# A change to a kernel

A Trainium2 kernel in Tile for eight cores. Each change is traced through the code before it is run; then its result is given, and at the end why.

## The inputs

From the reference program:

~~~python
kernel_name = 'mk_perceiver_d1_seqx_r4_670a15'
~~~

The reference program's inputs, by name, type and shape, before any split over the cores:

~~~text
x: bfloat16 [4, 256, 256]
ctx_1024: bfloat16 [4, 4096, 256]
L0_xattn_w1_w: bfloat16 [256, 256]
L0_xattn_w1_b: bfloat16 [256]
L0_xattn_w2_w: bfloat16 [256, 512]
L0_xattn_w2_b: bfloat16 [256]
L0_attn_q_w: bfloat16 [256, 256]
L0_attn_q_b: bfloat16 [256]
L0_attn_k_w: bfloat16 [256, 256]
L0_attn_k_b: bfloat16 [256]
L0_attn_v_w: bfloat16 [256, 256]
L0_attn_v_b: bfloat16 [256]
L0_attn_o_w: bfloat16 [256, 256]
L0_attn_o_b: bfloat16 [256]
L0_ffn_gate_w: bfloat16 [8, 256]
L0_ffn_wg: bfloat16 [8, 1024, 256]
L0_ffn_wu: bfloat16 [8, 1024, 256]
L0_ffn_wd: bfloat16 [8, 256, 1024]
~~~

## The kernel

This version passes the check below.

~~~python
import ml_dtypes
import numpy as np
from concourse import bass, mybir
from concourse.replica_groups import get_hbm_peer
BF = mybir.dt.bfloat16
F32 = mybir.dt.float32
I32 = mybir.dt.int32
ACTF = mybir.ActivationFunctionType
OP = mybir.AluOpType
AX = mybir.AxisListType
GROUPS = [list(range(8))]
NEG = -1.0e30
CAP = 64
def input_shard_spec():
    pair = ("core_a", "core_b")
    return {
        "x": (pair, None, None),
        "ctx_1024": (pair, "hbm", None),
    }
def kernel(tc, ins, outs):
    nc = tc.nc
    PE = nc.tensor
    V = nc.vector
    A = nc.scalar
    G = nc.gpsimd
    ident_np = np.eye(128, dtype=np.float32)
    tri_np = np.triu(np.ones((128, 128), np.float32), 1)
    iota_np = np.tile(np.arange(1, 129, dtype=np.float32)[None, :], (128, 1))
    parity = (np.arange(128) // 16) % 2
    par_np = np.stack([1 - parity, parity], axis=1).astype(np.float32)
    const_np = np.concatenate([ident_np, tri_np, iota_np, par_np], axis=1).astype(ml_dtypes.bfloat16)
    q = np.arange(128) % 64
    blk = np.arange(128) // 64
    k = np.arange(128)
    ok = (k[None, :] >= q[:, None]) & (k[None, :] <= q[:, None] + 64)
    first = ok & ((blk[:, None] == 1) | (k[None, :] >= 64))
    mask_np = np.where(np.stack([first, ok]), 0.0, NEG).astype(ml_dtypes.bfloat16)
    const_d = nc.inline_tensor(const_np, name="const_tab")
    mask_d = nc.inline_tensor(mask_np, name="mask_tab")
    with (
        tc.tile_pool(name="sb", bufs=1) as sb,
        tc.tile_pool(name="wk", bufs=2) as wk,
        tc.tile_pool(name="pS", bufs=2, space=bass.MemoryType.PSUM) as pS,
        tc.tile_pool(name="pT", bufs=4, space=bass.MemoryType.PSUM) as pT,
    ):
        def T(shape, dt, name):
            return sb.tile(shape, dt, name=name)
        def ps2(name="s"):
            return pS.tile([128, 1024], F32, name=name, tag="s")
        def ps(name="m"):
            return pT.tile([128, 512], F32, name=name, tag="t")
        def pt(name="t"):
            return pT.tile([128, 512], F32, name=name, tag="t")[:].bitcast(BF)
        A.preload_act_table_set("natural_log_exp_and_others")
        pid = nc.sync.partition_id()
        half = pid % 2
        cst = T([128, 386], BF, "cst")
        x_bf = T([128, 2, 256], BF, "x_bf")
        ctx = T([128, 16, 256], BF, "ctx")
        w1T = T([128, 2, 256], BF, "w1T")
        ctxT = T([128, 2, 2048], BF, "ctxT")
        w2T = T([128, 4, 256], BF, "w2T")
        wT = {nm: T([128, 2, 256], BF, "wT_" + nm) for nm in ("q", "k", "v", "o")}
        wgT = T([128, 2, 1024], BF, "wgT")
        wuT = T([128, 2, 1024], BF, "wuT")
        wdT = T([128, 8, 256], BF, "wdT")
        mask = T([128, 128], BF, "mask")
        wsrc = {nm: ins[f"L0_ffn_{nm}"] for nm in ("wg", "wu", "wd")}
        xin = ins["x"][0]
        csrc = ins["ctx_1024"][0]
        A.dma_start(out=cst[:], in_=const_d[:, :])
        nc.sync.dma_start(out=x_bf[:, 0, :], in_=xin[bass.ds(half * 128, 128), :])
        nc.sync.dma_start(out=x_bf[:, 1, :], in_=xin[bass.ds(128 - half * 128, 128), :])
        nc.sync.dma_start_transpose(out=w1T[:], in_=ins["L0_xattn_w1_w"][:, :])
        for i in range(4):
            nc.sync.dma_start_transpose(out=ctxT[:, :, 512 * i : 512 * i + 512], in_=csrc[512 * i : 512 * i + 512, :])
        cnat = csrc.rearrange("(n p) d -> p n d", p=128)
        for i in range(2):
            nc.sync.dma_start(out=ctx[:, 8 * i : 8 * i + 8, :], in_=cnat[:, 8 * i : 8 * i + 8, :])
        nc.sync.dma_start_transpose(out=w2T[:], in_=ins["L0_xattn_w2_w"][:, :])
        nc.sync.dma_start(out=mask[:], in_=mask_d[bass.ds(half, 1), :, :].rearrange("a p k -> (a p) k"))
        for nm in ("q", "k", "v", "o"):
            nc.sync.dma_start_transpose(out=wT[nm][:], in_=ins[f"L0_attn_{nm}_w"][:, :])
        for nm, dst in (("wg", wgT), ("wu", wuT), ("wd", wdT)):
            nc.sync.dma_start_transpose(out=dst[:], in_=wsrc[nm][bass.ds(pid, 1), :, :].rearrange("a r c -> (a r) c"))
        b1r = T([2, 128], BF, "b1r")
        G.dma_start(out=b1r[:], in_=ins["L0_xattn_w1_b"].rearrange("(n p) -> n p", p=128))
        def expert_view(nm, e):
            return wsrc[nm][bass.ds(e, 1), :, :].rearrange("a (n p) d -> p (a n) d", p=128)
        brow = T([6, 128], BF, "brow")
        b2r = T([1, 256], BF, "b2r")
        obr = T([1, 256], BF, "obr")
        gaten = T([8, 256], BF, "gaten")
        G.dma_start(out=b2r[:], in_=ins["L0_xattn_w2_b"].rearrange("(a n) -> a n", a=1))
        for r, nm in ((0, "v"), (2, "q"), (4, "k")):
            G.dma_start(out=brow[r : r + 2, :], in_=ins[f"L0_attn_{nm}_b"].rearrange("(n p) -> n p", p=128))
        G.dma_start(out=obr[:], in_=ins["L0_attn_o_b"].rearrange("(a n) -> a n", a=1))
        G.dma_start(out=gaten[:], in_=ins["L0_ffn_gate_w"][:, :])
        ident = cst[:, 0:128]
        tri = cst[:, 128:256]
        iota = cst[:, 256:384]
        ones = T([128, 128], BF, "ones")
        V.memset(ones[:], 1.0)
        one = ones[0:1, :]
        zero = T([128, 512], BF, "zero")
        V.memset(zero[:], 0.0)
        epsb = T([128, 1], F32, "epsb")
        V.memset(epsb[:], 1e-5)
        def tr(dst, src):
            PE.transpose(dst, src, ident[0 : src.shape[0], 0 : src.shape[0]])
        def warm(n, pool=ps):
            p = pool("warm")
            for _ in range(n):
                PE.matmul(p[:, 0:512], lhsT=zero[:, 0:128], rhs=zero[:], start=True, stop=True)
        def rstd(src, nm):
            st = wk.tile([128, 6], F32, name="st" + nm)
            mv = wk.tile([128, 2], F32, name="mv" + nm)
            rs = wk.tile([128, 1], F32, name="rs" + nm)
            V.bn_stats(out=st[:], in_=src)
            V.bn_aggr(out=mv[:], in_=st[:])
            A.activation(rs[:], mv[:, 1:2], ACTF.Ln, bias=epsb[:, 0:1])
            A.activation(rs[:], rs[:], ACTF.Exp, scale=-0.5)
            return mv, rs
        def layernorm(src, dst, nm):
            mv, rs = rstd(src, nm)
            V.tensor_scalar(dst, src, mv[:, 0:1], rs[:, 0:1], OP.subtract, OP.mult)
        h1 = T([128, 2, 256], BF, "h1")
        b1c = T([128, 2], F32, "b1c")
        h1T = T([128, 2, 256], BF, "h1T")
        bfT = T([128, 2, 256], BF, "bfT")
        negm = T([128, 2, 2], F32, "negm")
        ssum = T([128, 2, 2, 2], F32, "ssum")
        negM = T([128, 2], F32, "negM")
        av = T([128, 2, 2], F32, "av")
        cv = T([128, 2, 2], F32, "cv")
        stot = T([128, 2], F32, "stot")
        rtot = T([128, 2], F32, "rtot")
        lse = T([128, 2], F32, "lse")
        zA = T([128, 130], F32, "zA")
        zB = T([128, 128], F32, "zB")
        rA = T([128, 130], F32, "rA")
        rB = T([128, 128], F32, "rB")
        zs = {1: zA[:].bitcast(BF)[:, 0:256], 0: zB[:].bitcast(BF)}
        zr = {0: rA[:].bitcast(BF)[:, 0:256], 1: rB[:].bitcast(BF)}
        units = [(1, 0), (1, 1), (0, 0), (0, 1)]
        cps, sps, pr, ptp, prT, ozp, oTt, z0 = {}, {}, {}, {}, {}, {}, {}, {}
        def s_mm(u):
            t, kh = units[u]
            sps[u] = ps2()
            for c in range(2):
                for dc in range(2):
                    k0 = 1024 * kh + 512 * c
                    PE.matmul(sps[u][:, 512 * c : 512 * c + 512], lhsT=bfT[:, dc, t * 128 : t * 128 + 128], rhs=ctxT[:, dc, k0 : k0 + 512], start=dc == 0, stop=dc == 1)
        def s_max(u):
            t, kh = units[u]
            V.tensor_reduce(negm[:, t, kh : kh + 1], sps[u][:], AX.X, OP.max, negate=True)
        def s_exp(u, c):
            t, kh = units[u]
            if c == 0:
                pr[u] = wk.tile([128, 8, 128], BF, name="pr")
            A.activation(
                pr[u][:, 4 * c : 4 * c + 4, :].rearrange("p a b -> p (a b)"), sps[u][:, 512 * c : 512 * c + 512], ACTF.Exp,
                bias=negm[:, t, kh : kh + 1], accum_out=ssum[:, t, kh, c : c + 1],
            )
        def stats_max(t):
            V.tensor_tensor(negM[:, t : t + 1], negm[:, t, 0:1], negm[:, t, 1:2], OP.min)
            A.activation(av[:, t, :], negm[:, t, :], ACTF.Exp, bias=negM[:, t : t + 1], scale=-1.0)
        def stats_sum(t):
            V.tensor_mul(ssum[:, t], av[:, t, :].unsqueeze(2).to_broadcast([128, 2, 2]), ssum[:, t])
            V.tensor_reduce(stot[:, t : t + 1], ssum[:, t].rearrange("p a b -> p (a b)"), AX.X, OP.add)
        def stats_end(t):
            A.activation(lse[:, 1 - t : 2 - t], stot[:, t : t + 1], ACTF.Ln)
            V.reciprocal(rtot[:, t : t + 1], stot[:, t : t + 1])
            V.tensor_scalar_mul(cv[:, t, :], av[:, t, :], rtot[:, t : t + 1])
            V.tensor_sub(zA[:, 129 - t : 130 - t], lse[:, 1 - t : 2 - t], negM[:, t : t + 1])
        def pt_mm(u, c):
            if c == 0:
                ptp[u] = pt("pp")
                prT[u] = wk.tile([128, 8, 128], BF, name="prT")
            for j in range(4 * c, 4 * c + 4):
                tr(ptp[u][:, j * 128 : j * 128 + 128], pr[u][:, j, :])
        def pt_cp(u, c, op):
            op(prT[u][:, 4 * c : 4 * c + 4, :].rearrange("p a b -> p (a b)"), ptp[u][:, 512 * c : 512 * c + 512])
        def o_mm(u):
            t, kh = units[u]
            ozp[u] = ps("oz")
            for dc in range(2):
                for j in range(8):
                    PE.matmul(ozp[u][:, dc * 128 : dc * 128 + 128], lhsT=ctx[:, 8 * kh + j, dc * 128 : dc * 128 + 128], rhs=prT[u][:, j, :], start=j == 0, stop=j == 7)
            oTt[u] = wk.tile([128, 2, 128], BF, name="oT")
        def o_cp(u):
            A.copy(oTt[u][:].rearrange("p a b -> p (a b)"), ozp[u][:, 0:256])
        def z_mm(u):
            for dc in range(2):
                PE.matmul(ozp[u][:, 256:512], lhsT=oTt[u][:, dc, :], rhs=w2T[:, 2 + dc, :], start=dc == 0, stop=dc == 1)
        def z_out(u):
            t, kh = units[u]
            if kh == 0:
                z0[t] = wk.tile([128, 256], F32, name="z0")
                A.mul(z0[t][:], ozp[u][:, 256:512], cv[:, t, 0:1])
            else:
                V.scalar_tensor_tensor(zs[t], ozp[u][:, 256:512], cv[:, t, 1:2], z0[t][:], OP.mult, OP.add)
        def send(dst, src, stream):
            with tc.collective(replica_groups=GROUPS, shared_outs=[dst[:]], sems=1, stream=stream) as cc:
                (recv,) = cc.sems
                for arm in tc.SwitchCoreId(engines=[mybir.EngineType.Pool], n=128):
                    peer = get_hbm_peer(arm.pa)
                    cc.remote_dma(
                        dst[:], src[:], remote_sem=recv, pid=peer.peer_pid,
                        routing_id=peer.peer_routing_id, dma_engine_mask=peer.peer_dma_mask,
                    )
                cc.wait_inc(recv, 16, acquire=[dst[:]])
        gT = T([128, 2, 8], BF, "gT")
        pm = T([128, 2], F32, "pm")
        bcol = T([128, 6], F32, "bcol")
        bvb = T([128, 2], BF, "bvb")
        bqm = T([128, 2], F32, "bqm")
        obr2 = T([1, 256], BF, "obr2")
        cb = T([128, 2], F32, "cb")
        wp = T([128, 2], F32, "wp")
        wo = T([128, 2], F32, "wo")
        dg = T([128, 3, 128], BF, "dg")
        x1 = T([128, 2, 256], BF, "x1")
        h2 = T([128, 2, 256], BF, "h2")
        h2T = T([128, 2, 192], BF, "h2T")
        QT = T([128, 2, 2, 128], BF, "QT")
        KT = T([128, 2, 192], BF, "KT")
        Va = T([128, 2, 16, 32], BF, "Va")
        G.memset(Va[:], 1.0)
        nm4 = T([128, 4, 4], BF, "nm4")
        Pw = T([128, 4, 4, 128], BF, "Pw")
        PwT = T([128, 16, 128], BF, "PwT")
        rec = T([128, 16, 1], F32, "rec")
        att = T([128, 16, 16], BF, "att")
        attT = T([128, 2, 128], BF, "attT")
        x2 = T([128, 256], BF, "x2")
        x2T = T([128, 2, 128], BF, "x2T")
        h3 = T([128, 256], BF, "h3")
        top = T([128, 8], F32, "top")
        sel = T([128, 8], BF, "sel")
        pos = T([128, 8], F32, "pos")
        S0 = T([128, 8, CAP], BF, "S0")
        nv1 = T([128, 1], F32, "nv1")
        ew = T([128, 8], F32, "ew")
        den = T([128, 1], F32, "den")
        wgt = T([128, 8], F32, "wgt")
        wov = T([128, 8], F32, "wov")
        cntf = T([1, 1], F32, "cntf")
        cnti = T([1, 1], I32, "cnti")
        W0 = T([128, 4, 8, 16], BF, "W0")
        W0T = T([128, 4, 128], BF, "W0T")
        xs = T([128, 8, 2, CAP], BF, "xs")
        xe = T([128, 8, 2, CAP], BF, "xe")
        gsum = T([8, 1], F32, "gsum")
        gcen = T([8, 256], BF, "gcen")
        gscr = T([8, 256], BF, "gscr")
        def expert_part(k, raw, dst, ops, p=None, halves=(0, 1)):
            if p is None:
                p = pt("ep")
            src, out, m = raw[k // 2], dst[k // 2], k % 2
            for i in [4 * h + n for h in halves for n in range(4)]:
                if k < 4:
                    tr(p[:, i * 128 : i * 128 + 128], src[:, i, m * 128 : m * 128 + 128])
                else:
                    tr(p[:, i * 128 : i * 128 + 128], src[:, i % 2, (4 * m + i // 2) * 128 : (4 * m + i // 2) * 128 + 128])
            for h in halves:
                view = out[:, m, 512 * h : 512 * h + 512] if k < 4 else out[:, 4 * m + 2 * h : 4 * m + 2 * h + 2, :].rearrange("p a b -> p (a b)")
                ops[h](view, p[:, 512 * h : 512 * h + 512])
        basep = {}
        def make_base(t):
            basep[t] = ps("bs")
            PE.matmul(basep[t][:, 0:256], lhsT=one, rhs=b2r[:], start=True, stop=False)
            PE.matmul(basep[t][:, 0:256], lhsT=ident, rhs=x_bf[:, t, :], start=False, stop=False)
            for dc in range(2):
                PE.matmul(basep[t][:, 0:256], lhsT=h1T[:, dc, t * 128 : t * 128 + 128], rhs=w2T[:, dc, :], start=False, stop=False)
        DV, AC = V.tensor_copy, A.copy
        eng = mybir.EngineType
        with tc.manual_schedule(engines={eng.PE, eng.Activation, eng.DVE}):
            G.tensor_scalar(pm[:], cst[:, 384:386], 0.25, None, OP.mult)
            warm(6, ps2)
            ln = {t: rstd(x_bf[:, t, :], f"a{t}") for t in (1, 0)}
            for t in (1, 0):
                V.tensor_scalar(h1[:, t, :], x_bf[:, t, :], ln[t][0][:, 0:1], ln[t][1][:, 0:1], OP.subtract, OP.mult)
            hp, bp = {}, {}
            def bf_tr(t):
                hp[t] = pt("hp")
                for dc in range(2):
                    tr(hp[t][:, dc * 128 : dc * 128 + 128], h1[:, t, dc * 128 : dc * 128 + 128])
            def bf_cp(t):
                DV(h1T[:, :, t * 128 : t * 128 + 128], hp[t][:, 0:256].rearrange("p (a b) -> p a b", a=2))
            def bf_mm(t, p):
                bp[t] = p
                for kc in range(2):
                    for dc in range(2):
                        PE.matmul(p[:, kc * 128 : kc * 128 + 128], lhsT=w1T[:, dc, kc * 128 : kc * 128 + 128], rhs=h1T[:, dc, t * 128 : t * 128 + 128], start=dc == 0, stop=dc == 1)
            def bf_out(t):
                for kc in range(2):
                    V.tensor_scalar(bfT[:, kc, t * 128 : t * 128 + 128], bp[t][:, kc * 128 : kc * 128 + 128], b1c[:, kc : kc + 1], 1.0 / 16.0, OP.add, OP.mult)
            bf_tr(1)
            tr(hp[1][:, 512:514], b1r[:])
            bf_cp(1)
            DV(b1c[:], hp[1][:, 512:514])
            bf_mm(1, ps2("bp"))
            bf_tr(0)
            bf_out(1)
            s_mm(0)
            bf_cp(0)
            s_max(0)
            bf_mm(0, ps("bp"))
            s_mm(1)
            s_exp(0, 0)
            s_exp(0, 1)
            bf_out(0)
            s_max(1)
            pt_mm(0, 0)
            pt_mm(0, 1)
            pt_cp(0, 0, DV)
            pt_cp(0, 1, DV)
            s_exp(1, 0)
            s_mm(2)
            s_exp(1, 1)
            s_max(2)
            o_mm(0)
            stats_max(1)
            o_cp(0)
            pt_mm(1, 0)
            pt_mm(1, 1)
            pt_cp(1, 0, DV)
            pt_cp(1, 1, DV)
            s_mm(3)
            s_exp(2, 0)
            s_exp(2, 1)
            stats_sum(1)
            s_max(3)
            z_mm(0)
            o_mm(1)
            stats_end(1)
            o_cp(1)
            pt_mm(2, 0)
            pt_mm(2, 1)
            pt_cp(2, 0, DV)
            pt_cp(2, 1, DV)
            s_exp(3, 0)
            s_exp(3, 1)
            z_out(0)
            z_mm(1)
            stats_max(0)
            z_out(1)
            btp = pt()
            tr(btp[:, 0:6], brow[:])
            A.copy(bcol[:], btp[:, 0:6])
            A.copy(bvb[:], btp[:, 0:2])
            A.activation(gscr[:], gaten[:], ACTF.Copy, scale=-1.0 / 256.0, accum_out=gsum[:])
            G.tensor_scalar(gcen[:], gaten[:], gsum[:, 0:1], None, OP.add)
            o_mm(2)
            o_cp(2)
            pt_mm(3, 0)
            pt_mm(3, 1)
            pt_cp(3, 0, DV)
            stats_sum(0)
            pt_cp(3, 1, DV)
            stats_end(0)
            send(rA, zA, "pairA")
            z_mm(2)
            z_out(2)
            make_base(0)
            o_mm(3)
            V.tensor_scalar_mul(bqm[:], pm[:], bcol[:, 3:4])
            make_base(1)
            qwp = pt("gp")
            for dc in range(2):
                tr(qwp[:, dc * 8 : 8 + dc * 8], gcen[:, dc * 128 : dc * 128 + 128])
            for t in range(2):
                V.tensor_sub(cb[:, t : t + 1], zA[:, 129 - t : 130 - t], rA[:, 128 + t : 129 + t])
            V.tensor_scalar_min(cb[:], cb[:], 80.0)
            A.activation(cb[:], cb[:], ACTF.Exp)
            o_cp(3)
            A.copy(gT[:].rearrange("p a b -> p (a b)"), qwp[:, 0:16])
            V.tensor_scalar_add(wp[:], cb[:], 1.0)
            V.reciprocal(wp[:], wp[:])
            V.tensor_mul(wo[:], wp[:], cb[:])
            V.tensor_scalar_mul(dg[:, 0, :], ident, wp[:, 0:1])
            V.tensor_scalar_mul(dg[:, 1, :], ident, wo[:, 1:2])
            V.tensor_scalar_mul(dg[:, 2, :], ident, wp[:, 1:2])
            z_mm(3)
            PE.matmul(basep[0][:, 0:256], lhsT=dg[:, 0, :], rhs=zr[0], start=False, stop=True)
            PE.matmul(basep[1][:, 0:256], lhsT=dg[:, 1, :], rhs=zs[1], start=False, stop=False)
            z_out(3)
            send(rB, zB, "pairB")
            V.scalar_tensor_tensor(x1[:, 0, :], zs[0], wo[:, 0:1], basep[0][:, 0:256], OP.mult, OP.add)
            sw = [ps2("sw") for _ in range(2)]
            sb_ = [sw[j // 2][:, 512 * (j % 2) : 512 * (j % 2) + 512] for j in range(4)]
            for j in range(2):
                PE.matmul(sb_[j], lhsT=ident, rhs=mask[:].unsqueeze(1).to_broadcast([128, 4, 128]), start=True, stop=True)
            PE.matmul(basep[1][:, 0:256], lhsT=dg[:, 2, :], rhs=zr[1], start=False, stop=True)
            for j in range(2, 4):
                PE.matmul(sb_[j], lhsT=ident, rhs=mask[:].unsqueeze(1).to_broadcast([128, 4, 128]), start=True, stop=True)
            ln = {0: rstd(x1[:, 0, :], "b0"), 1: rstd(basep[1][:, 0:256], "b1")}
            V.tensor_scalar(h2[:, 0, :], x1[:, 0, :], ln[0][0][:, 0:1], ln[0][1][:, 0:1], OP.subtract, OP.mult)
            V.tensor_scalar(h2[:, 1, :], basep[1][:, 0:256], ln[1][0][:, 0:1], ln[1][1][:, 0:1], OP.subtract, OP.mult)
            hp = pt()
            for dc in range(2):
                tr(hp[:, dc * 128 : dc * 128 + 128], h2[:, 0, dc * 128 : dc * 128 + 128])
            V.tensor_copy(h2T[:, :, 64:192], hp[:, 0:256].rearrange("p (a b) -> p a b", a=2))
            hp = pt()
            for dc in range(2):
                tr(hp[:, dc * 128 : dc * 128 + 128], h2[:, 1, dc * 128 : dc * 128 + 128])
            V.tensor_copy(h2T[:, :, 0:64], hp[:, 0:256].rearrange("p (a b) -> p a b", a=2)[:, :, 64:128])
            qps = [ps("qp") for _ in range(2)]
            for c in range(2):
                for dc in range(2):
                    PE.matmul(qps[c][:, 0:128], lhsT=wT["q"][:, dc, c * 128 : c * 128 + 128], rhs=h2T[:, dc, 64:192], start=dc == 0, stop=dc == 1)
            kps = [ps("kp") for _ in range(2)]
            for c in range(2):
                for dc in range(2):
                    PE.matmul(kps[c][:, 0:192], lhsT=wT["k"][:, dc, c * 128 : c * 128 + 128], rhs=h2T[:, dc, :], start=dc == 0, stop=dc == 1)
            for e in range(2):
                V.tensor_scalar(QT[:, 0, e, :], qps[0][:, 0:128], bcol[:, 2:3], pm[:, e : e + 1], OP.add, OP.mult)
                A.activation(QT[:, 1, e, :], qps[1][:, 0:128], ACTF.Identity, bias=bqm[:, e : e + 1], scale=pm[:, e : e + 1])
            V.tensor_scalar_add(KT[:, 0, :], kps[0][:, 0:192], bcol[:, 4:5])
            A.activation(KT[:, 1, :], kps[1][:, 0:192], ACTF.Identity, bias=bcol[:, 5:6])
            for j in range(4):
                for c in range(2):
                    for e in range(2):
                        for sq in range(2):
                            PE.matmul(
                                sb_[j][sq * 64 : sq * 64 + 64, (2 * c + e) * 128 : (2 * c + e) * 128 + 128],
                                lhsT=QT[32 * j : 32 * j + 32, c, e, sq * 64 : sq * 64 + 64],
                                rhs=KT[32 * j : 32 * j + 32, c, sq * 64 : sq * 64 + 128],
                                start=False, stop=True, skip_group_check=True,
                            )
            vp = ps("vp")
            for sq in (1, 0):
                for dc in range(2):
                    PE.matmul(vp[:, sq * 256 : sq * 256 + 256], lhsT=h2T[:, dc, sq * 64 : sq * 64 + 128], rhs=wT["v"][:, dc, :], start=dc == 0, stop=dc == 1)
            for sq in range(2):
                A.copy(Va[:, sq, :, 0:16], vp[:, sq * 256 : sq * 256 + 256].rearrange("p (h d) -> p h d", d=16))
            wpt = {}
            def w_sub(j):
                PE.matmul(sb_[j], lhsT=ident, rhs=nm4[:, j, :].unsqueeze(2).to_broadcast([128, 4, 128]), start=False, stop=True, skip_group_check=True)
            def w_exp(j):
                A.activation(Pw[:, j].rearrange("p a b -> p (a b)"), sb_[j], ACTF.Exp)
            def w_tr(j, op):
                p = pt("wpt")
                for g in range(4):
                    tr(p[:, g * 128 : g * 128 + 128], Pw[:, j, g, :])
                op(PwT[:, 4 * j : 4 * j + 4, :].rearrange("p a b -> p (a b)"), p[:, 0:512])
            def w_pv(j):
                for g in range(4):
                    hd = 8 * (g // 2) + 2 * j + g % 2
                    for sq in range(2):
                        PE.matmul(po[sq * 64 : sq * 64 + 64, hd, 0:17], lhsT=PwT[:, 4 * j + g, sq * 64 : sq * 64 + 64], rhs=Va[:, sq, hd, 0:17], start=True, stop=True)
            for j in range(4):
                V.tensor_reduce(nm4[:, j, :], sb_[j].rearrange("p (g n) -> p g n", g=4), AX.X, OP.max, negate=True)
            w_sub(0)
            w_sub(1)
            obp = ps("obp")
            for dc in range(2):
                PE.matmul(obp[0:1, 0:256], lhsT=bvb[:, dc : dc + 1], rhs=wT["o"][:, dc, :], start=dc == 0, stop=dc == 1)
            w_exp(0)
            w_exp(1)
            w_sub(2)
            w_sub(3)
            V.tensor_add(obr2[:], obp[0:1, 0:256], obr[:])
            w_tr(0, V.tensor_copy)
            w_exp(2)
            w_exp(3)
            w_tr(1, V.tensor_copy)
            po = ps("pw")[:].rearrange("p (h d) -> p h d", d=32)
            w_pv(0)
            w_tr(2, V.tensor_copy)
            w_pv(1)
            w_tr(3, V.tensor_copy)
            w_pv(2)
            w_pv(3)
            warm(1)
            V.reciprocal(rec[:], po[:, :, 16:17])
            V.tensor_mul(att[:], po[:, :, 0:16], rec[:].to_broadcast([128, 16, 16]))
            px = ps("px")
            PE.matmul(px[:, 0:256], lhsT=ident, rhs=x1[:, 0, :], start=True, stop=False)
            PE.matmul(px[:, 0:256], lhsT=one, rhs=obr2[:], start=False, stop=False)
            ap_ = pt()
            for dc in range(2):
                tr(ap_[:, dc * 128 : dc * 128 + 128], att[:].rearrange("p h d -> p (h d)")[:, dc * 128 : dc * 128 + 128])
            V.tensor_copy(attT[:].rearrange("p a b -> p (a b)"), ap_[:, 0:256])
            for dc in range(2):
                PE.matmul(px[:, 0:256], lhsT=attT[:, dc, :], rhs=wT["o"][:, dc, :], start=False, stop=dc == 1)
            A.copy(x2[:], px[:, 0:256])
            ln3 = rstd(px[:, 0:256], "c")
            xp = pt()
            for dc in range(2):
                tr(xp[:, dc * 128 : dc * 128 + 128], x2[:, dc * 128 : dc * 128 + 128])
            V.tensor_copy(x2T[:].rearrange("p a b -> p (a b)"), xp[:, 0:256])
            pl = ps("pl")
            warm(1)
            for dc in range(2):
                PE.matmul(pl[:, 0:8], lhsT=x2T[:, dc, :], rhs=gT[:, dc, :], start=dc == 0, stop=dc == 1)
            warm(2)
            V.max(out=top[:], in_=pl[:, 0:8])
            V.tensor_scalar(sel[:], pl[:, 0:8], top[:, 1:2], None, OP.is_ge)
            V.tensor_scalar(h3[:], x2[:], ln3[0][:, 0:1], ln3[1][:, 0:1], OP.subtract, OP.mult)
            pc = ps("pc")
            PE.matmul(pc[:, 0:8], lhsT=tri, rhs=sel[:], start=True, stop=True)
            warm(2)
            V.scalar_tensor_tensor(pos[:], pc[:, 0:8], 1.0, sel[:], OP.add, OP.mult)
            dp = [ps("dp") for _ in range(2)]
            for hh in range(2):
                V.tensor_tensor(
                    S0[:, 4 * hh : 4 * hh + 4, :], iota[:, 0:CAP].unsqueeze(1).to_broadcast([128, 4, CAP]),
                    pos[:, 4 * hh : 4 * hh + 4].unsqueeze(2).to_broadcast([128, 4, CAP]), OP.is_equal,
                )
                for hc in range(2):
                    PE.matmul(dp[hc][:, 256 * hh : 256 * hh + 256], lhsT=h3[:, hc * 128 : hc * 128 + 128], rhs=S0[:, 4 * hh : 4 * hh + 4, :].rearrange("p e s -> p (e s)"), start=True, stop=True)
            V.tensor_copy(xs[:, :, 0, :], dp[0][:].rearrange("p (e s) -> p e s", e=8))
            A.copy(xs[:, :, 1, :], dp[1][:].rearrange("p (e s) -> p e s", e=8))
            PE.matmul(pc[0:1, 16:24], lhsT=ones[:, 0:1], rhs=sel[:], start=True, stop=True)
            warm(1)
            V.tensor_scalar(nv1[:], top[:, 0:1], ln3[1][:, 0:1], -1.0, OP.mult, OP.mult)
            A.activation(ew[:], pl[:, 0:8], ACTF.Exp, bias=nv1[:, 0:1], scale=ln3[1][:, 0:1])
            V.tensor_reduce(cntf[:], pc[0:1, 16:24], AX.X, OP.max)
            V.tensor_copy(cnti[:], cntf[:])
            V.tensor_mul(wgt[:], ew[:], sel[:])
            V.tensor_reduce(den[:], wgt[:], AX.X, OP.add)
            V.reciprocal(den[:], den[:])
            V.tensor_scalar_mul(wgt[:], wgt[:], den[:, 0:1])
            V.tensor_scalar(wov[:], pos[:], float(CAP), None, OP.is_gt)
            V.tensor_mul(wov[:], wov[:], wgt[:])
            V.tensor_mul(
                W0[:].rearrange("p c e s -> p e c s"), S0[:].rearrange("p e (c s) -> p e c s", s=16),
                wgt[:].unsqueeze(2).unsqueeze(3).to_broadcast([128, 8, 4, 16]),
            )
            A.preload_act_table_set("silu_and_others")
            warm(1)
        with tc.collective(replica_groups=GROUPS, shared_outs=[xe[:]], sems=1, stream="disp") as cc:
            (recv,) = cc.sems
            inc = cc.remote_dma_broadcast_einops(
                xe[:].rearrange("p r c s -> p r (c s)"), xs[:].rearrange("p e c s -> p e (c s)"),
                remote_sem=recv, rearrange="R p S f -> S p R f",
            )
            cc.wait_inc(recv, inc, acquire=[xe[:]])
        hid = T([128, 8, 512], BF, "hid")
        with tc.manual_schedule(engines={eng.PE, eng.Activation, eng.DVE}):
            for ic in range(8):
                if ic % 2 == 0:
                    pp = ps2("gu")
                    pg, pu = pp[:, 0:512], pp[:, 512:1024]
                else:
                    pg, pu = ps("g")[:], ps("u")[:]
                for w, dst in ((wgT, pg), (wuT, pu)):
                    for hc in range(2):
                        PE.matmul(dst, lhsT=w[:, hc, ic * 128 : ic * 128 + 128], rhs=xe[:, :, hc, :].rearrange("p r (c s) -> p c r s", s=16), start=hc == 0, stop=hc == 1)
                sg = wk.tile([128, 512], BF, name="sg")
                A.activation(sg[:], pg, ACTF.Silu)
                V.tensor_mul(hid[:, ic, :], sg[:], pu)
                if ic == 3:
                    wtp = pt()
                    for c in range(4):
                        tr(wtp[:, c * 128 : c * 128 + 128], W0[:, c].rearrange("p e s -> p (e s)"))
                    A.copy(W0T[:].rearrange("p a b -> p (a b)"), wtp[:, 0:512])
        ys = T([128, 4, 256], BF, "ys")
        ye = T([128, 4, 256], BF, "ye")
        for c in range(4):
            p = ps()
            for ic in range(8):
                PE.matmul(p[:, 0:256], lhsT=hid[:, ic, 128 * c : 128 * c + 128], rhs=wdT[:, ic, :], start=ic == 0, stop=ic == 7)
            (V.tensor_copy if c % 2 == 0 else A.copy)(ys[:, c, :], p[:, 0:256])
        for k in range(2):
            part = ye[:, 2 * k : 2 * k + 2, :]
            with tc.collective(replica_groups=GROUPS, shared_outs=[part], sems=1, stream=f"ret{k}") as cc:
                (recv,) = cc.sems
                inc = cc.remote_dma_broadcast_einops(part, ys[:, 2 * k : 2 * k + 2, :], remote_sem=recv, rearrange="R (S p) c f -> S (R p) c f")
                cc.wait_inc(recv, inc, acquire=[part])
        cnt = nc.values_load(cnti[0:1, 0:1], engines=[eng.PE, eng.Activation, eng.DVE, eng.SP, eng.Pool], min_val=0, max_val=128)
        with tc.If(cnt > CAP):
            h3T2 = T([128, 2, 128], BF, "h3T2")
            acc = T([128, 256], F32, "acc")
            V.tensor_copy(acc[:], x2[:])
            p = pt()
            for dc in range(2):
                tr(p[:, dc * 128 : dc * 128 + 128], h3[:, dc * 128 : dc * 128 + 128])
            V.tensor_copy(h3T2[:].rearrange("p a b -> p (a b)"), p[:, 0:256])
            with tc.For_i(0, 8, 1) as e:
                raw = {}
                for nm, shape in (("wg", [128, 8, 256]), ("wu", [128, 8, 256]), ("wd", [128, 2, 1024])):
                    raw[nm] = wk.tile(shape, BF, name="raw_" + nm)
                    nc.sync.dma_start(out=raw[nm][:], in_=expert_view(nm, e))
                gt = wk.tile([128, 2, 1024], BF, name="ov_g")
                ut = wk.tile([128, 2, 1024], BF, name="ov_u")
                dt_ = wk.tile([128, 8, 256], BF, name="ov_d")
                for k in range(6):
                    expert_part(k, (raw["wg"], raw["wu"], raw["wd"]), (gt, ut, dt_), (V.tensor_copy, A.copy))
                hd_ = wk.tile([128, 8, 128], BF, name="ov_h")
                for ic in range(8):
                    pg, pu = ps("g"), ps("u")
                    for w, dst in ((gt, pg), (ut, pu)):
                        for hc in range(2):
                            PE.matmul(dst[:, 0:128], lhsT=w[:, hc, ic * 128 : ic * 128 + 128], rhs=h3T2[:, hc, :], start=hc == 0, stop=hc == 1)
                    sg = wk.tile([128, 128], BF, name="ov_s")
                    A.activation(sg[:], pg[:, 0:128], ACTF.Silu)
                    V.tensor_mul(hd_[:, ic, :], sg[:], pu[:, 0:128])
                p = ps()
                for ic in range(8):
                    PE.matmul(p[:, 0:256], lhsT=hd_[:, ic, :], rhs=dt_[:, ic, :], start=ic == 0, stop=ic == 7)
                V.scalar_tensor_tensor(acc[:], p[:, 0:256], wov[:, bass.ds(e, 1)], acc[:], OP.mult, OP.add)
            V.tensor_copy(x2[:], acc[:])
        p = ps()
        for c in range(4):
            PE.matmul(p[:, 0:256], lhsT=W0T[:, c, :], rhs=ye[:, c, :], start=c == 0, stop=c == 3)
        fin = T([128, 256], BF, "fin")
        V.tensor_add(fin[:], p[:, 0:256], x2[:])
        allr = T([128, 8, 256], BF, "allr")
        osrc = outs[0][:, :, :].flatten().rearrange("(r p f) -> p r f", r=8, p=128)
        for k, (a, b) in enumerate(((0, 64), (64, 96), (96, 128))):
            part = allr[a:b]
            with tc.collective(replica_groups=GROUPS, shared_outs=[part], sems=1, stream=f"gath{k}") as cc:
                (recv,) = cc.sems
                inc = cc.remote_dma_broadcast_einops(part, fin[a:b, :], remote_sem=recv, repeat="R p f -> S p R f")
                cc.wait_inc(recv, inc, acquire=[part])
            (A if k == 1 else nc.sync).dma_start(out=osrc[a:b], in_=part)
~~~

## The check

Each version is built for the chip and then run in the instruction-level simulator with its race detector on. The run must end, and the outputs must be finite and agree with the reference within bounds. A version can fail by a data race, a semaphore race, a deadlock, NaN or inf, wrong values, a read of memory that it has not written, or a refusal by the build. The simulator fills memory that was never written with NaN and refuses most reads of bytes that still belong to an earlier tile. Tile gives a tile its slot at its first write; tiles of one tag take their slots in the order in which the code first writes them, while other ready work may be reordered; a deadlock over slots is found when the kernel is built. The race detector takes semaphore waits and drains, with what follows from them, as order. Queue order serves between TensorE's matmuls and transposes, except in the row-tile case below; on another engine it does not order a compute instruction's write after an earlier compute instruction's read, whatever the distance. It also counts as data races, when nothing orders them, two engines on one PSUM bank and 32-partition quadrant, reads included; two matmuls from different row tiles of one tiling mode into one bank and quadrant; and two Pool instructions in which different Q7 cores both read or both write the same 16 partitions, the cores being counted from each operand's start partition. A wait on an engine's compute instruction covers its earlier compute instructions. Most reads of SBUF or PSUM bytes last written under another tensor's name are refused, padding included.

## Change 1, to the kernel above

~~~diff
--- before.py
+++ after.py
@@ -40,20 +40,25 @@
     with (
         tc.tile_pool(name="sb", bufs=1) as sb,
         tc.tile_pool(name="wk", bufs=2) as wk,
-        tc.tile_pool(name="pS", bufs=2, space=bass.MemoryType.PSUM) as pS,
-        tc.tile_pool(name="pT", bufs=4, space=bass.MemoryType.PSUM) as pT,
+        tc.tile_pool(name="pT", bufs=1, space=bass.MemoryType.PSUM) as pT,
     ):
         def T(shape, dt, name):
             return sb.tile(shape, dt, name=name)
+        ring = {"lo": 0, "hi": 2}
+        def bank(i, name):
+            return pT.tile([128, 512], F32, name=name, tag=f"b{i}")
         def ps2(name="s"):
-            return pS.tile([128, 1024], F32, name=name, tag="s")
+            ring["lo"] = (ring["lo"] + 1) % 4
+            return bank((ring["lo"] + 3) % 4, name)
         def ps(name="m"):
-            return pT.tile([128, 512], F32, name=name, tag="t")
+            ring["hi"] = (ring["hi"] + 1) % 4
+            return bank(4 + (ring["hi"] + 3) % 4, name)
         def pt(name="t"):
-            return pT.tile([128, 512], F32, name=name, tag="t")[:].bitcast(BF)
+            return ps(name)[:].bitcast(BF)
         A.preload_act_table_set("natural_log_exp_and_others")
-        pid = nc.sync.partition_id()
-        half = pid % 2
+        wgT = T([128, 2, 1024], BF, "wgT")
+        wuT = T([128, 2, 1024], BF, "wuT")
+        wdT = T([128, 8, 256], BF, "wdT")
         cst = T([128, 386], BF, "cst")
         x_bf = T([128, 2, 256], BF, "x_bf")
         ctx = T([128, 16, 256], BF, "ctx")
@@ -61,32 +66,36 @@
         ctxT = T([128, 2, 2048], BF, "ctxT")
         w2T = T([128, 4, 256], BF, "w2T")
         wT = {nm: T([128, 2, 256], BF, "wT_" + nm) for nm in ("q", "k", "v", "o")}
-        wgT = T([128, 2, 1024], BF, "wgT")
-        wuT = T([128, 2, 1024], BF, "wuT")
-        wdT = T([128, 8, 256], BF, "wdT")
         mask = T([128, 128], BF, "mask")
+        wgn = T([128, 8, 256], BF, "wgn")
+        wun = T([128, 8, 256], BF, "wun")
+        wdn = T([128, 2, 1024], BF, "wdn")
         wsrc = {nm: ins[f"L0_ffn_{nm}"] for nm in ("wg", "wu", "wd")}
         xin = ins["x"][0]
         csrc = ins["ctx_1024"][0]
-        A.dma_start(out=cst[:], in_=const_d[:, :])
-        nc.sync.dma_start(out=x_bf[:, 0, :], in_=xin[bass.ds(half * 128, 128), :])
-        nc.sync.dma_start(out=x_bf[:, 1, :], in_=xin[bass.ds(128 - half * 128, 128), :])
+        cnat = csrc.rearrange("(n p) d -> p n d", p=128)
+        def expert_view(nm, e):
+            return wsrc[nm][bass.ds(e, 1), :, :].rearrange("a (n p) d -> p (a n) d", p=128)
         nc.sync.dma_start_transpose(out=w1T[:], in_=ins["L0_xattn_w1_w"][:, :])
-        for i in range(4):
-            nc.sync.dma_start_transpose(out=ctxT[:, :, 512 * i : 512 * i + 512], in_=csrc[512 * i : 512 * i + 512, :])
-        cnat = csrc.rearrange("(n p) d -> p n d", p=128)
+        apid = A.partition_id()
+        ahalf = apid % 2
+        A.dma_start(out=x_bf[:, 1, :], in_=xin[bass.ds(128 - ahalf * 128, 128), :])
+        A.dma_start(out=x_bf[:, 0, :], in_=xin[bass.ds(ahalf * 128, 128), :])
+        G.dma_start(out=cst[:], in_=const_d[:, :])
         for i in range(2):
-            nc.sync.dma_start(out=ctx[:, 8 * i : 8 * i + 8, :], in_=cnat[:, 8 * i : 8 * i + 8, :])
+            nc.sync.dma_start_transpose(out=ctxT[:, :, 1024 * i : 1024 * i + 1024], in_=csrc[1024 * i : 1024 * i + 1024, :])
+        for i in range(2):
+            A.dma_start(out=ctx[:, 8 * i : 8 * i + 8, :], in_=cnat[:, 8 * i : 8 * i + 8, :])
         nc.sync.dma_start_transpose(out=w2T[:], in_=ins["L0_xattn_w2_w"][:, :])
-        nc.sync.dma_start(out=mask[:], in_=mask_d[bass.ds(half, 1), :, :].rearrange("a p k -> (a p) k"))
         for nm in ("q", "k", "v", "o"):
             nc.sync.dma_start_transpose(out=wT[nm][:], in_=ins[f"L0_attn_{nm}_w"][:, :])
-        for nm, dst in (("wg", wgT), ("wu", wuT), ("wd", wdT)):
-            nc.sync.dma_start_transpose(out=dst[:], in_=wsrc[nm][bass.ds(pid, 1), :, :].rearrange("a r c -> (a r) c"))
+        pid = nc.sync.partition_id()
+        half = pid % 2
+        nc.sync.dma_start(out=mask[:], in_=mask_d[bass.ds(half, 1), :, :].rearrange("a p k -> (a p) k"))
+        for nm, dst in (("wg", wgn), ("wu", wun), ("wd", wdn)):
+            nc.sync.dma_start(out=dst[:], in_=expert_view(nm, pid))
         b1r = T([2, 128], BF, "b1r")
         G.dma_start(out=b1r[:], in_=ins["L0_xattn_w1_b"].rearrange("(n p) -> n p", p=128))
-        def expert_view(nm, e):
-            return wsrc[nm][bass.ds(e, 1), :, :].rearrange("a (n p) d -> p (a n) d", p=128)
         brow = T([6, 128], BF, "brow")
         b2r = T([1, 256], BF, "b2r")
         obr = T([1, 256], BF, "obr")
@@ -108,7 +117,7 @@
         V.memset(epsb[:], 1e-5)
         def tr(dst, src):
             PE.transpose(dst, src, ident[0 : src.shape[0], 0 : src.shape[0]])
-        def warm(n, pool=ps):
+        def warm(n, pool=ps2):
             p = pool("warm")
             for _ in range(n):
                 PE.matmul(p[:, 0:512], lhsT=zero[:, 0:128], rhs=zero[:], start=True, stop=True)
@@ -146,20 +155,22 @@
         cps, sps, pr, ptp, prT, ozp, oTt, z0 = {}, {}, {}, {}, {}, {}, {}, {}
         def s_mm(u):
             t, kh = units[u]
-            sps[u] = ps2()
             for c in range(2):
+                sps[u, c] = bank(2 * (u % 2) + c, "s")
                 for dc in range(2):
                     k0 = 1024 * kh + 512 * c
-                    PE.matmul(sps[u][:, 512 * c : 512 * c + 512], lhsT=bfT[:, dc, t * 128 : t * 128 + 128], rhs=ctxT[:, dc, k0 : k0 + 512], start=dc == 0, stop=dc == 1)
+                    PE.matmul(sps[u, c][:], lhsT=bfT[:, dc, t * 128 : t * 128 + 128], rhs=ctxT[:, dc, k0 : k0 + 512], start=dc == 0, stop=dc == 1)
         def s_max(u):
             t, kh = units[u]
-            V.tensor_reduce(negm[:, t, kh : kh + 1], sps[u][:], AX.X, OP.max, negate=True)
+            cm = [wk.tile([128, 1], F32, name=f"cm{c}") for c in range(2)]
+            for c in range(2):
+                V.tensor_reduce(cm[c][:], sps[u, c][:], AX.X, OP.max, negate=True)
+            V.tensor_tensor(negm[:, t, kh : kh + 1], cm[0][:], cm[1][:], OP.min)
         def s_exp(u, c):
             t, kh = units[u]
-            if c == 0:
-                pr[u] = wk.tile([128, 8, 128], BF, name="pr")
+            pr[u, c] = wk.tile([128, 4, 128], BF, name=f"pr{c}")
             A.activation(
-                pr[u][:, 4 * c : 4 * c + 4, :].rearrange("p a b -> p (a b)"), sps[u][:, 512 * c : 512 * c + 512], ACTF.Exp,
+                pr[u, c][:].rearrange("p a b -> p (a b)"), sps[u, c][:], ACTF.Exp,
                 bias=negm[:, t, kh : kh + 1], accum_out=ssum[:, t, kh, c : c + 1],
             )
         def stats_max(t):
@@ -174,19 +185,18 @@
             V.tensor_scalar_mul(cv[:, t, :], av[:, t, :], rtot[:, t : t + 1])
             V.tensor_sub(zA[:, 129 - t : 130 - t], lse[:, 1 - t : 2 - t], negM[:, t : t + 1])
         def pt_mm(u, c):
-            if c == 0:
-                ptp[u] = pt("pp")
-                prT[u] = wk.tile([128, 8, 128], BF, name="prT")
-            for j in range(4 * c, 4 * c + 4):
-                tr(ptp[u][:, j * 128 : j * 128 + 128], pr[u][:, j, :])
+            ptp[u, c] = bank(4 + c, "pp")[:].bitcast(BF)
+            for j in range(4):
+                tr(ptp[u, c][:, j * 128 : j * 128 + 128], pr[u, c][:, j, :])
         def pt_cp(u, c, op):
-            op(prT[u][:, 4 * c : 4 * c + 4, :].rearrange("p a b -> p (a b)"), ptp[u][:, 512 * c : 512 * c + 512])
+            prT[u, c] = wk.tile([128, 4, 128], BF, name=f"prT{c}")
+            op(prT[u, c][:].rearrange("p a b -> p (a b)"), ptp[u, c][:, 0:512])
         def o_mm(u):
             t, kh = units[u]
-            ozp[u] = ps("oz")
+            ozp[u] = bank(6 + u % 2, "oz")
             for dc in range(2):
                 for j in range(8):
-                    PE.matmul(ozp[u][:, dc * 128 : dc * 128 + 128], lhsT=ctx[:, 8 * kh + j, dc * 128 : dc * 128 + 128], rhs=prT[u][:, j, :], start=j == 0, stop=j == 7)
+                    PE.matmul(ozp[u][:, dc * 128 : dc * 128 + 128], lhsT=ctx[:, 8 * kh + j, dc * 128 : dc * 128 + 128], rhs=prT[u, j // 4][:, j % 4, :], start=j == 0, stop=j == 7)
             oTt[u] = wk.tile([128, 2, 128], BF, name="oT")
         def o_cp(u):
             A.copy(oTt[u][:].rearrange("p a b -> p (a b)"), ozp[u][:, 0:256])
@@ -227,7 +237,7 @@
         KT = T([128, 2, 192], BF, "KT")
         Va = T([128, 2, 16, 32], BF, "Va")
         G.memset(Va[:], 1.0)
-        nm4 = T([128, 4, 4], BF, "nm4")
+        nm4 = [T([128, 4], BF, f"nm4_{j}") for j in range(4)]
         Pw = T([128, 4, 4, 128], BF, "Pw")
         PwT = T([128, 16, 128], BF, "PwT")
         rec = T([128, 16, 1], F32, "rec")
@@ -251,9 +261,18 @@
         W0T = T([128, 4, 128], BF, "W0T")
         xs = T([128, 8, 2, CAP], BF, "xs")
         xe = T([128, 8, 2, CAP], BF, "xe")
+        ye = T([128, 4, 256], BF, "ye")
+        allr = T([128, 8, 256], BF, "allr")
         gsum = T([8, 1], F32, "gsum")
         gcen = T([8, 256], BF, "gcen")
         gscr = T([8, 256], BF, "gscr")
+        def expert_piece(k, ops=None):
+            expert_part(k, (wgn, wun, wdn), (wgT, wuT, wdT), ops or (A.copy, A.copy))
+        eps = {}
+        def expert_half(k, h):
+            if h == 0:
+                eps[k] = ps2("eh")[:].bitcast(BF)
+            expert_part(k, (wgn, wun, wdn), (wgT, wuT, wdT), (A.copy, A.copy), eps[k], (h,))
         def expert_part(k, raw, dst, ops, p=None, halves=(0, 1)):
             if p is None:
                 p = pt("ep")
@@ -268,7 +287,7 @@
                 ops[h](view, p[:, 512 * h : 512 * h + 512])
         basep = {}
         def make_base(t):
-            basep[t] = ps("bs")
+            basep[t] = bank(4 + t, "bs")
             PE.matmul(basep[t][:, 0:256], lhsT=one, rhs=b2r[:], start=True, stop=False)
             PE.matmul(basep[t][:, 0:256], lhsT=ident, rhs=x_bf[:, t, :], start=False, stop=False)
             for dc in range(2):
@@ -277,22 +296,22 @@
         eng = mybir.EngineType
         with tc.manual_schedule(engines={eng.PE, eng.Activation, eng.DVE}):
             G.tensor_scalar(pm[:], cst[:, 384:386], 0.25, None, OP.mult)
-            warm(6, ps2)
+            warm(8, ps2)
             ln = {t: rstd(x_bf[:, t, :], f"a{t}") for t in (1, 0)}
             for t in (1, 0):
                 V.tensor_scalar(h1[:, t, :], x_bf[:, t, :], ln[t][0][:, 0:1], ln[t][1][:, 0:1], OP.subtract, OP.mult)
             hp, bp = {}, {}
             def bf_tr(t):
-                hp[t] = pt("hp")
+                hp[t] = bank(7 - t, "hp")[:].bitcast(BF)
                 for dc in range(2):
                     tr(hp[t][:, dc * 128 : dc * 128 + 128], h1[:, t, dc * 128 : dc * 128 + 128])
             def bf_cp(t):
                 DV(h1T[:, :, t * 128 : t * 128 + 128], hp[t][:, 0:256].rearrange("p (a b) -> p a b", a=2))
-            def bf_mm(t, p):
-                bp[t] = p
+            def bf_mm(t):
+                bp[t] = bank(5 - t, "bp")
                 for kc in range(2):
                     for dc in range(2):
-                        PE.matmul(p[:, kc * 128 : kc * 128 + 128], lhsT=w1T[:, dc, kc * 128 : kc * 128 + 128], rhs=h1T[:, dc, t * 128 : t * 128 + 128], start=dc == 0, stop=dc == 1)
+                        PE.matmul(bp[t][:, kc * 128 : kc * 128 + 128], lhsT=w1T[:, dc, kc * 128 : kc * 128 + 128], rhs=h1T[:, dc, t * 128 : t * 128 + 128], start=dc == 0, stop=dc == 1)
             def bf_out(t):
                 for kc in range(2):
                     V.tensor_scalar(bfT[:, kc, t * 128 : t * 128 + 128], bp[t][:, kc * 128 : kc * 128 + 128], b1c[:, kc : kc + 1], 1.0 / 16.0, OP.add, OP.mult)
@@ -300,25 +319,25 @@
             tr(hp[1][:, 512:514], b1r[:])
             bf_cp(1)
             DV(b1c[:], hp[1][:, 512:514])
-            bf_mm(1, ps2("bp"))
+            bf_mm(1)
             bf_tr(0)
             bf_out(1)
+            bf_cp(0)
             s_mm(0)
-            bf_cp(0)
             s_max(0)
-            bf_mm(0, ps("bp"))
+            bf_mm(0)
+            bf_out(0)
             s_mm(1)
             s_exp(0, 0)
             s_exp(0, 1)
-            bf_out(0)
             s_max(1)
             pt_mm(0, 0)
             pt_mm(0, 1)
             pt_cp(0, 0, DV)
             pt_cp(0, 1, DV)
             s_exp(1, 0)
+            s_exp(1, 1)
             s_mm(2)
-            s_exp(1, 1)
             s_max(2)
             o_mm(0)
             stats_max(1)
@@ -332,6 +351,8 @@
             s_exp(2, 1)
             stats_sum(1)
             s_max(3)
+            for buf in (rA[0:1, 0:1], rB[0:1, 0:1], xe[0:1, 0, 0, 0:1], ye[0:1, 0, 0:1], ye[0:1, 2, 0:1], allr[0:1, 0, 0:1], allr[64:65, 0, 0:1], allr[96:97, 0, 0:1]):
+                G.tensor_copy(buf, negm[0:1, 0, 1:2])
             z_mm(0)
             o_mm(1)
             stats_end(1)
@@ -346,7 +367,7 @@
             z_mm(1)
             stats_max(0)
             z_out(1)
-            btp = pt()
+            btp = bank(0, "bt")[:].bitcast(BF)
             tr(btp[:, 0:6], brow[:])
             A.copy(bcol[:], btp[:, 0:6])
             A.copy(bvb[:], btp[:, 0:2])
@@ -363,11 +384,11 @@
             send(rA, zA, "pairA")
             z_mm(2)
             z_out(2)
-            make_base(0)
             o_mm(3)
             V.tensor_scalar_mul(bqm[:], pm[:], bcol[:, 3:4])
+            make_base(0)
             make_base(1)
-            qwp = pt("gp")
+            qwp = bank(1, "gp")[:].bitcast(BF)
             for dc in range(2):
                 tr(qwp[:, dc * 8 : 8 + dc * 8], gcen[:, dc * 128 : dc * 128 + 128])
             for t in range(2):
@@ -388,8 +409,7 @@
             z_out(3)
             send(rB, zB, "pairB")
             V.scalar_tensor_tensor(x1[:, 0, :], zs[0], wo[:, 0:1], basep[0][:, 0:256], OP.mult, OP.add)
-            sw = [ps2("sw") for _ in range(2)]
-            sb_ = [sw[j // 2][:, 512 * (j % 2) : 512 * (j % 2) + 512] for j in range(4)]
+            sb_ = [ps2("sw")[:] for _ in range(4)]
             for j in range(2):
                 PE.matmul(sb_[j], lhsT=ident, rhs=mask[:].unsqueeze(1).to_broadcast([128, 4, 128]), start=True, stop=True)
             PE.matmul(basep[1][:, 0:256], lhsT=dg[:, 2, :], rhs=zr[1], start=False, stop=True)
@@ -419,6 +439,7 @@
                 A.activation(QT[:, 1, e, :], qps[1][:, 0:128], ACTF.Identity, bias=bqm[:, e : e + 1], scale=pm[:, e : e + 1])
             V.tensor_scalar_add(KT[:, 0, :], kps[0][:, 0:192], bcol[:, 4:5])
             A.activation(KT[:, 1, :], kps[1][:, 0:192], ACTF.Identity, bias=bcol[:, 5:6])
+            expert_piece(0, (V.tensor_copy, V.tensor_copy))
             for j in range(4):
                 for c in range(2):
                     for e in range(2):
@@ -437,7 +458,7 @@
                 A.copy(Va[:, sq, :, 0:16], vp[:, sq * 256 : sq * 256 + 256].rearrange("p (h d) -> p h d", d=16))
             wpt = {}
             def w_sub(j):
-                PE.matmul(sb_[j], lhsT=ident, rhs=nm4[:, j, :].unsqueeze(2).to_broadcast([128, 4, 128]), start=False, stop=True, skip_group_check=True)
+                PE.matmul(sb_[j], lhsT=ident, rhs=nm4[j][:].unsqueeze(2).to_broadcast([128, 4, 128]), start=False, stop=True, skip_group_check=True)
             def w_exp(j):
                 A.activation(Pw[:, j].rearrange("p a b -> p (a b)"), sb_[j], ACTF.Exp)
             def w_tr(j, op):
@@ -451,7 +472,7 @@
                     for sq in range(2):
                         PE.matmul(po[sq * 64 : sq * 64 + 64, hd, 0:17], lhsT=PwT[:, 4 * j + g, sq * 64 : sq * 64 + 64], rhs=Va[:, sq, hd, 0:17], start=True, stop=True)
             for j in range(4):
-                V.tensor_reduce(nm4[:, j, :], sb_[j].rearrange("p (g n) -> p g n", g=4), AX.X, OP.max, negate=True)
+                V.tensor_reduce(nm4[j][:], sb_[j].rearrange("p (g n) -> p g n", g=4), AX.X, OP.max, negate=True)
             w_sub(0)
             w_sub(1)
             obp = ps("obp")
@@ -466,6 +487,7 @@
             w_exp(2)
             w_exp(3)
             w_tr(1, V.tensor_copy)
+            expert_piece(1)
             po = ps("pw")[:].rearrange("p (h d) -> p h d", d=32)
             w_pv(0)
             w_tr(2, V.tensor_copy)
@@ -473,6 +495,7 @@
             w_tr(3, V.tensor_copy)
             w_pv(2)
             w_pv(3)
+            expert_piece(2)
             warm(1)
             V.reciprocal(rec[:], po[:, :, 16:17])
             V.tensor_mul(att[:], po[:, :, 0:16], rec[:].to_broadcast([128, 16, 16]))
@@ -483,19 +506,23 @@
             for dc in range(2):
                 tr(ap_[:, dc * 128 : dc * 128 + 128], att[:].rearrange("p h d -> p (h d)")[:, dc * 128 : dc * 128 + 128])
             V.tensor_copy(attT[:].rearrange("p a b -> p (a b)"), ap_[:, 0:256])
+            expert_half(3, 0)
             for dc in range(2):
                 PE.matmul(px[:, 0:256], lhsT=attT[:, dc, :], rhs=wT["o"][:, dc, :], start=False, stop=dc == 1)
             A.copy(x2[:], px[:, 0:256])
+            expert_half(3, 1)
             ln3 = rstd(px[:, 0:256], "c")
             xp = pt()
             for dc in range(2):
                 tr(xp[:, dc * 128 : dc * 128 + 128], x2[:, dc * 128 : dc * 128 + 128])
+            expert_half(4, 0)
             V.tensor_copy(x2T[:].rearrange("p a b -> p (a b)"), xp[:, 0:256])
             pl = ps("pl")
             warm(1)
             for dc in range(2):
                 PE.matmul(pl[:, 0:8], lhsT=x2T[:, dc, :], rhs=gT[:, dc, :], start=dc == 0, stop=dc == 1)
             warm(2)
+            expert_half(4, 1)
             V.max(out=top[:], in_=pl[:, 0:8])
             V.tensor_scalar(sel[:], pl[:, 0:8], top[:, 1:2], None, OP.is_ge)
             V.tensor_scalar(h3[:], x2[:], ln3[0][:, 0:1], ln3[1][:, 0:1], OP.subtract, OP.mult)
@@ -530,6 +557,7 @@
                 wgt[:].unsqueeze(2).unsqueeze(3).to_broadcast([128, 8, 4, 16]),
             )
             A.preload_act_table_set("silu_and_others")
+            expert_piece(5, (V.tensor_copy, V.tensor_copy))
             warm(1)
         with tc.collective(replica_groups=GROUPS, shared_outs=[xe[:]], sems=1, stream="disp") as cc:
             (recv,) = cc.sems
@@ -541,11 +569,7 @@
         hid = T([128, 8, 512], BF, "hid")
         with tc.manual_schedule(engines={eng.PE, eng.Activation, eng.DVE}):
             for ic in range(8):
-                if ic % 2 == 0:
-                    pp = ps2("gu")
-                    pg, pu = pp[:, 0:512], pp[:, 512:1024]
-                else:
-                    pg, pu = ps("g")[:], ps("u")[:]
+                pg, pu = (ps2("g")[:], ps2("u")[:]) if ic % 2 == 0 else (ps("g")[:], ps("u")[:])
                 for w, dst in ((wgT, pg), (wuT, pu)):
                     for hc in range(2):
                         PE.matmul(dst, lhsT=w[:, hc, ic * 128 : ic * 128 + 128], rhs=xe[:, :, hc, :].rearrange("p r (c s) -> p c r s", s=16), start=hc == 0, stop=hc == 1)
@@ -558,7 +582,6 @@
                         tr(wtp[:, c * 128 : c * 128 + 128], W0[:, c].rearrange("p e s -> p (e s)"))
                     A.copy(W0T[:].rearrange("p a b -> p (a b)"), wtp[:, 0:512])
         ys = T([128, 4, 256], BF, "ys")
-        ye = T([128, 4, 256], BF, "ye")
         for c in range(4):
             p = ps()
             for ic in range(8):
@@ -608,7 +631,6 @@
             PE.matmul(p[:, 0:256], lhsT=W0T[:, c, :], rhs=ye[:, c, :], start=c == 0, stop=c == 3)
         fin = T([128, 256], BF, "fin")
         V.tensor_add(fin[:], p[:, 0:256], x2[:])
-        allr = T([128, 8, 256], BF, "allr")
         osrc = outs[0][:, :, :].flatten().rearrange("(r p f) -> p r f", r=8, p=128)
         for k, (a, b) in enumerate(((0, 64), (64, 96), (96, 128))):
             part = allr[a:b]
~~~

### Trace

**Step 1. Hunks in diff order.**
- PSUM: pools `pS` and `pT` with tags `s` and `t` become one pool, bufs=1, tags b0 to b7. `ps2` cycles b0..b3 and `ps` cycles b4..b7; `bank(i)` picks one.
- Loads: `x_bf` and `ctx` go to the ACT queue with a new `apid`; `cst` goes to Pool; `ctxT` is two 1024-row transposes. `wgn/wun/wdn` are loaded plainly, replacing the DMA transposes into `wgT/wuT/wdT`.
- `warm` defaults to `ps2`.
- `s_mm/s_max/s_exp/pt_mm/pt_cp/o_mm` work per 512-column half; new tags are `cm0/1`, `pr0/1`, `prT0/1`.
- `nm4` splits into four tiles; `ye` and `allr` are declared earlier.
- `expert_piece` and `expert_half` are added, with calls for k=0..5.
- `make_base`, `bf_tr`, `bf_mm`, `btp` and `qwp` use fixed banks; some calls move.
- Eight Pool `tensor_copy` writes seed `rA, rB, xe, ye, allr`.
- `sb_` becomes four `ps2` tiles, and the gate/up loop takes one bank per tile.

**Step 2. Do fixed banks deadlock in the first half?** PE, ACT and DVE keep code order, so a cycle needs a bank's new first write to precede an old tile's last access in the code.
- b6: `hp[1]` is read by `bf_cp(1)` and the `b1c` copy, before `o_mm(0)`. `o_mm(2)` follows `z_out(0)`.
- b7: `hp[0]` is read by `bf_cp(0)`; `o_mm(1)` comes later; `o_mm(3)` follows `z_out(1)`.
- b4/b5: `bp[1]` and `bp[0]` are read by `bf_out(1)` and `bf_out(0)`, both before `pt_mm(0,0)`. Each later `pt_mm(u,·)` follows `pt_cp(u-1,·)`. `make_base(0/1)` follows `pt_cp(3,1,DV)`.
- b0/b1: `warm(8)`, then s for u=0, then u=2. `s_mm(2)` stands after `s_exp(0,1)`. `btp` on b0 and `qwp` on b1 come after `s_exp(2,1)`.
- b2/b3: `s_mm(3)` follows `s_exp(1,1)`.

No lifetime overlaps in these eight banks.

**Step 3. The rings after that.** `ring["hi"]=2`: the first `ps` sets 3 and returns 4+(6%4)=b6.
The sequence is hp b6, hp b7, qps b4 b5, kps b6 b7, piece 0 b4, vp b5, obp b6, w_tr(0) b7, w_tr(1) b4, piece 1 b5, po b6, w_tr(2) b7, w_tr(3) b4, piece 2 b5, px b6, ap_ b7, xp b4, pl b5, pc b6, dp b7 b4, piece 5 b5.

The long-lived ones need care. `basep[1]` on b5 is last read by the `h2[:, 1, :]` line, before `qps`. `po` is read by `rec` and `att` before `px`. `px` ends at `rstd(px...)`, before `pc`. `pl` on b5 is last read by the `ew` activation, before piece 5. `pc` on b6 is read into `cntf` before ic=1 takes b6 and b7.

The gate loop continues: ic=3 b4 b5, `wtp` b6, ic=5 b7 b4, ic=7 b5 b6. Each previous owner was consumed by `Silu`, `tensor_mul` or the `W0T` copy earlier.

**Step 4. The low ring.** `warm(8)` takes b0, so `sb_` is b1, b2, b3, b0: four distinct banks. Later takes are warm b1, half 3 b2, half 4 b3, warm b0, warm b1, warm b2, warm b3, warm b0.
Could a warm matmul take the bank of a half-filled `eps`? `eps[4]` holds b3 from `expert_half(4, 0)` to `expert_half(4, 1)`; the two warms between take b0 and b1. b3 returns only after the cell-count matmul. `eps[3]` is finished before b2 is retaken. The gate loop's even trips take b1 b2, b3 b0, then repeat after consumption.

**Step 5. Accumulation and bank conflicts.** The Trainium skill's PSUM page says a start clears bits over the whole bank in the written quadrants. Does a start or transpose land in an open group? `sb_[j]` owns its bank from mask to `w_exp`; piece 0 writes b4. `basep[0/1]` own b4/b5, with `qwp` on b1. In `o_mm` the dc groups run one after another, and `z_mm` starts after both end.
Row tile j writes only `sb_[j]`, so row tiles do not share a bank. Half copies on ACT and the next half's transposes use one tile, whose same-bank accesses are ordered.

**Step 6. wk slots, two each.** `pr(2,c)` is first written in `s_exp(2,c)`, after `pt_mm(0,c)`. `prT(2,c)` follows `o_mm(0)`; `prT(3,c)` follows `o_mm(1)`. `oT(2)` follows `z_mm(0)`, and `oT(3)` at `o_cp(3)` follows `z_mm(1)`. `cm` is consumed inside `s_max`.

**Step 7. Values in the split softmax.** Each `cm` is −max of 512 columns, and OP.min of the two is −max of 1024, as before. `o_mm` reads `prT[u, j // 4][:, j % 4, :]`: j=0 gives (0,0), j=3 (0,3), j=7 (1,3). These agree with key blocks 8kh+j.

**Step 8. Expert weights.** Is every part of `wgT/wuT/wdT` written? k=0,1 fill wg, 2,3 wu, 4,5 wd; k=3 and k=4 run both halves. For k=0 block i=7 is `wgn[:,7,0:128]`, rows 896..1023, landing at `wgT[:,0,896:1024]`. For k=5, i=5 reads `wdn[:,1,768:896]` and lands in column block 5, which with h=1 is `out[:, 6:8]`, row 6, second 128. That is wd transposed.
Transposes are BF into 1024 BF columns, one 2 KiB bank, unit step with even runs, which the PSUM page requires. All calls precede the gate matmuls.

**Step 9. Loads.** `ahalf` comes from ACT's own register and issues on ACT; `pid` on SP. `x_bf` slices keep their index formulas. `ctxT` halves cover 0:1024 and 1024:2048. The Trainium skill warns that transposes from two streams corrupt each other; all remaining ones are on `nc.sync`, while ACT and Pool issue plain copies. `expert_view` gives [128,8,256] and [128,2,1024], matching the new tiles. Growth is 12 KiB, and the listed tiles stay well short of the usable SBUF.

**Step 10. Pool seeds.** Source `negm[0:1, 0, 1:2]` is written by `s_max(3)`, unit (0,1), on the line just above. Every copy is [1,1], SBUF to SBUF, with output starts 0, 64 or 96. Core 0 serves each operand's first 16 partitions.
Could a peer's data land before the seed and be overwritten? Each destination is in `shared_outs`, so the seed is an earlier local access of the collective's own buffer, ordered ahead of its ready signal. No cycle arises: `s_max(3)` needs nothing remote, and it precedes the first send.

**Step 11. The overflow branch.** It takes banks by `ps`/`pt` only, in sequence, each consumed before four more takes. The final `p` follows.

**Step 12. Weighing.** No overlap, missing writer or illegal operand was found. The riskiest new access is the seed of a remotely written buffer, closed by `shared_outs=[dst[:]]` and its kin; next is `eps[4]` on b3 across two warms, closed by `ring["lo"] + 1) % 4`. The forecast is a pass.

Verdict before the run: it passes the check (chance of passing: 85 in 100).

### Result

The version passed the check.

## Why change 1 passed

A near version deadlocked:

~~~text
concourse.bass_interp.DeadlockException: Deadlock detected!
Tile warm_1063 (needed by I-1064, InstMatmult from kernel.py::123) is waiting for a slot of tag 'b6' of pool 'pT' (bufs=1); all of that tag's slots are held by pl_1045.
If the tiles on a line above must be live at the same time, raise bufs= for their tag or give some of them another tag.
Core 0, ins I-1065, InstMatmult from kernel.py::123 deadlocked waiting for instruction I-1064, InstMatmult from kernel.py::123 to start in instruction I-1065
Core 0, ins I-1070, InstMatmult from kernel.py::540 deadlocked waiting for instruction I-1065, InstMatmult from kernel.py::123 to start in instruction I-1070
[cut]
~~~

From that version to this one:

~~~diff
--- before.py
+++ after.py
@@ -118,5 +118,5 @@
         def tr(dst, src):
             PE.transpose(dst, src, ident[0 : src.shape[0], 0 : src.shape[0]])
-        def warm(n, pool=ps):
+        def warm(n, pool=ps2):
             p = pool("warm")
             for _ in range(n):
~~~

The likeliest break was `pl`. It stays live from the gate matmul until `A.activation(ew[:], pl[:, 0:8], ...)`, and three `warm` calls fall between. What keeps it right is `def warm(n, pool=ps2):`, so warm tiles take only b0 to b3. The high ring then runs px b6, ap_ b7, xp b4, pl b5, pc b6, dp b7 and b4. Bank b5 returns only with `expert_piece(5, ...)`, after the `ew` line.

With `pool=ps`, the near version's warms step the high ring too. After piece 2 on b5 come warm b6, px b7, ap_ b4, xp b5, pl b6, warm b7, warm b4, pc b5, and then `warm(2)` on b6. The message agrees: `warm_1063` waits for tag 'b6' held by `pl_1045`. The remaining link is likely, since the message is cut. `ew` stands on ACT behind `A.copy(xs[:, :, 1, :], dp[1]...)`, whose dp matmuls stand on PE behind that warm.

The deciding rule comes from the code and the message: with bufs=1 a tag's new tile waits for the old tile's release, and a manually scheduled engine keeps code order. That deadlock leaves no program for a chip.

The trace in hindsight. The forecast was right. Steps 3 and 4 decided it together: step 3's high-ring sequence contains no warm tile, and step 4 places the warms on b0 to b3. Recounted, both sequences hold, with pl on b5 and `eps[4]` on b3.

One sentence is too narrow. Step 3 says that each previous owner in the gate loop was consumed by `Silu`, `tensor_mul` or the `W0T` copy. For ic=3, b4 and b5 come from dp[1] and piece 5, which the `xs` copy on ACT and the DVE copies of `expert_piece(5, ...)` read. Those reads also stand earlier in the code, so the conclusion holds.

Step 12 ranked the Pool seeds and `eps[4]` as the riskiest. The near run shows that `pl` across the `warm` calls was at least as fragile, though step 3 does close it with "last read by the `ew` activation, before piece 5".

Step 10's "ordered ahead of its ready signal" rested on builder behaviour that is not printed. The pass settles the doubt about seeds overwriting remote data for the checker only.

To carry over. When a tag pool becomes a ring of single-buffer banks, count every taker of each ring, warm-up helpers included. For each long-lived tile, check that its bank comes round again only after a last read that needs nothing queued behind the new write.
